# A change to a kernel

A Trainium2 kernel in raw Bass. Each change is traced through the code before it is run; then its result is given, and at the end why.

## The inputs

From the reference program:

~~~python
kernel_name = 'mk_conv_seq_d2_conv_nchw256_8c8d96'
~~~

The reference program's inputs, by name, type and shape:

~~~text
x: float32 [4, 256, 64, 64]
L0_conv_w1: float32 [128, 256, 7, 7]
L0_conv_b1: float32 [128]
L0_conv_w2: float32 [49, 128, 1, 1]
L0_conv_b2: float32 [49]
L1_conv_w1: float32 [64, 256, 1, 1]
L1_conv_g1: float32 [64]
L1_conv_b1: float32 [64]
L1_conv_w2: float32 [64, 64, 3, 3]
L1_conv_g2: float32 [64]
L1_conv_b2: float32 [64]
L1_conv_w3: float32 [256, 64, 1, 1]
L1_conv_g3: float32 [256]
L1_conv_b3: float32 [256]
~~~

## The kernel

This version passes the check below. Parts that the changes do not touch are left out, as marked.

~~~python
from contextlib import ExitStack
import numpy as np
import concourse.bass as bass
from concourse import mybir
F32 = mybir.dt.float32
F32R = mybir.dt.float32r
ALU = mybir.AluOpType
ACT = mybir.ActivationFunctionType
AX_X = mybir.AxisListType.X
P = 128
B, C, H, W = 4, 256, 64, 64
CB = C // P
K = 7
KK = K * K
KP = KK - 1
MID0 = 128
SH, SW = H // 2, W // 2
SPX = SH * SW
HALF = SPX // 2
HR = SH // 2
PAD = K // 2
NT = SH // 4
MID1 = 64
STEPS = 4 * B
EPS = 1e-5
PAIRS = 2 * B
XC = W + 2 * PAD + 2
XLEN = SH * XC + 6
NF = K * KP
BANK = 10 * KP
# ... lines 31 to 58 left out
LAG = 3
# ... lines 60 to 86 left out
def build(nc, x, w1, b1, w2, b2, v1, g1, c1, v2, g2, c2, v3, g3, c3, out):
# ... lines 88 to 91 left out
    with top:
        def sem(name):
            return top.enter_context(nc.semaphore(name))
        def sb(stack, name, shape, dt=F32):
            return stack.enter_context(nc.sbuf_tensor(name, shape, dt))
        ps = top.enter_context(nc.psum_tensor("ps", [P, 8, 512], F32))
        psR = [ps[:, 3, :], ps[:, 4, :]]
# ... lines 99 to 101 left out
        gavg = sb(top, "gavg", [P, P])
        stats1 = sb(top, "stats1", [MID1, 2 * STEPS, 6])
        bn = sb(top, "bn", [P, 8])
# ... lines 105 to 117 left out
        bias = sb(l0r, "bias", [P, BANK])
# ... lines 119 to 131 left out
        v1raw = sb(l0a, "v1raw", [MID1, C])
# ... lines 133 to 140 left out
        xT_hi = sb(l0b, "xT_hi", [P, XT_SLOTS, C], F32R)
        xT_lo = sb(l0b, "xT_lo", [P, XT_SLOTS, C], F32R)
        band_hi = sb(l0b, "band_hi", [P, 4, WIN, SW], F32R)
        band_lo = sb(l0b, "band_lo", [P, 4, WIN, SW], F32R)
        x1 = sb(l0b, "x1", [P, CB, HALF])
        x1_hi = sb(l0b, "x1_hi", [P, CB, HALF], F32R)
        x1_lo = sb(l0b, "x1_lo", [P, CB, HALF], F32R)
        y1 = sb(l0b, "y1", [MID1, 2, HALF])
# ... lines 149 to 152 left out
        raw = sb(l0b, "raw", [P, NT, PXB])
# ... lines 154 to 156 left out
        l1 = ExitStack()
        y = sb(l1, "y", [P, 8, SPX])
        v3_hi = sb(l1, "v3_hi", [P, 2, C], F32R)
        v3_lo = sb(l1, "v3_lo", [P, 2, C], F32R)
        stats = sb(l1, "stats", [P, 16, 6])
        sums = sb(l1, "sums", [P, 8])
        gm = sb(l1, "gm", [P, 16])
# ... lines 164 to 178 stand in the diff
        h1_hi = sb(h1s, "h1_hi", [P, B, 2, SH + 1, SW + 2], F32R)
        h1_lo = sb(h1s, "h1_lo", [P, B, 2, SH + 1, SW + 2], F32R)
        v3raw = sb(h1s, "v3raw", [P, CB, 2, MID1])
        vraw = ExitStack()
        v2raw = sb(vraw, "v2raw", [P, 2, MID1 * 9])
        vraw.close()
        vT = sb(h1s, "vT", [P, C])
        cov = sb(h1s, "cov", [P, P])
        quad = sb(h1s, "quad", [P, C])
# ... lines 188 to 193 stand in the diff
        x1in = sb(l1, "x1in", [P, 7, 4, SPX])
        hT = sb(l1, "hT", [P, 2, 4, 2 * P], F32R)
        l1.close()
        def x1_place(u):
            return y[:, 4:8, :] if u == 6 else x1in[:, (2, 3, 4, 5, 6, 1, None, 0)[u], :, :]
        def out_place(u):
            place = x1_place(u - 1) if u else y[:, 0:4, :]
            return place.rearrange("p i e -> p (i e)").rearrange("p (r c) -> p r c", c=W)
        zeroed, consts, masked = sem("zeroed"), sem("consts"), sem("masked")
        small_loaded, bn_loaded, w1_loaded = sem("small_loaded"), sem("bn_loaded"), [sem(f"w1_loaded{i}") for i in range(3)]
        w2_loaded = sem("w2_loaded")
        bands_zero, edge_done = sem("bands_zero"), sem("edge_done")
        prep_pe, prep_dve = sem("prep_pe"), sem("prep_dve")
        weff_done, whi_done, wf_done, wlo_done = sem("weff_done"), sem("whi_done"), sem("wf_done"), sem("wlo_done")
        v1_hi_done, v1_lo_done = sem("v1_hi_done"), sem("v1_lo_done")
        wmade, wsum_hi_done, wsum_lo_done = sem("wmade"), sem("wsum_hi_done"), sem("wsum_lo_done")
        stage_zero, product_done, staged = sem("stage_zero"), sem("product_done"), sem("staged")
        x_loaded = [sem(f"x_loaded{i}") for i in range(XBUFS)]
        pads_done, a_done, b_done, c_done = sem("pads_done"), sem("a_done"), sem("b_done"), sem("c_done")
        sig_dve, sig_pool, sig_step = sem("sig_dve"), sem("sig_pool"), sem("sig_step")
        sig_hi_done, sig_lo_done, chunk_done = sem("sig_hi_done"), sem("sig_lo_done"), sem("chunk_done")
        comb_done, spilled, add_done = sem("comb_done"), sem("spilled"), sem("add_done")
        max_done, sub_done, exp_done = sem("max_done"), sem("sub_done"), sem("exp_done")
        norm_done, probs_done = sem("norm_done"), sem("probs_done")
        scattered, raw_loaded = [sem("scattered0"), sem("scattered1")], [sem("raw_loaded0"), sem("raw_loaded1")]
        bt_done, band_hi_done, band_lo_done = sem("bt_done"), sem("band_hi_done"), sem("band_lo_done")
        xq_loaded = [sem("xq_loaded0"), sem("xq_loaded1")]
        raw2_loaded = sem("raw2_loaded")
        xq2_loaded = [sem(f"xq2_loaded{i}") for i in range(4)]
        xt_done, xT_hi_done, xT_lo_done = sem("xt_done"), sem("xT_hi_done"), sem("xT_lo_done")
        unit_done, x1_hi_done, x1_done, x1_lo_done = sem("unit_done"), sem("x1_hi_done"), sem("x1_done"), sem("x1_lo_done")
        y_done, yhalf_done, y1_done = sem("y_done"), sem("yhalf_done"), sem("y1_done")
        y1_stat = sem("y1_stat")
        x1_stored, y1_stored = [sem("x1_stored0"), sem("x1_stored1")], [sem("y1_stored0"), sem("y1_stored1")]
# ... lines 228 to 234 stand in the diff
        hT_ps, hT_hi_done, hT_lo_done, gram_done = sem("hT_ps"), sem("hT_hi_done"), sem("hT_lo_done"), sem("gram_done")
        quad_ps, sums_ps = sem("quad_ps"), sem("sums_ps")
        f_done, f_added, f_out = sem("f_done"), sem("f_added"), sem("f_out")
        x1_back = [sem(f"x1_back{u}") for u in range(8)]
        out_stored = sem("out_stored")
        block = top.enter_context(nc.Block())
        def schedule(q):
            conv = q // 2 if q < 2 * PAIRS else None
            first = SLOTS * q
            image = q - LAG if 0 <= q - LAG < STEPS else None
            tail = q - LAG - 1 if 0 <= q - LAG - 1 < STEPS else None
            coming = q - LAG + 1 if 0 <= q - LAG + 1 < STEPS else None
            soft = q // 2 - 1 if q % 2 == 0 and 0 <= q // 2 - 1 < PAIRS else None
            return conv, first, image, tail, coming, soft
        def image_parts(q, part):
            if q == LAG:
# ... lines 251 to 254 left out
        def positions(flat, off, step):
            return bass.AP(tensor=flat.tensor, offset=flat.offset + off,
                           ap=[list(flat.ap[0]), [step, 4 * JN], [4 * JN * step, 8], [1, 2]])
        def packed(flat):
            return flat.rearrange("p (m g b) -> p m g b", g=8, b=2)
        def every_fourth(flat, t):
            return flat[:, 2 * t:2 * t + 8 * SH * JN - 6].rearrange("p (m b) -> p m b", b=2)[:, ::4, :]
# ... lines 262 to 269 left out
        def last_unit(t):
            return max(i for i, (h, tt) in enumerate(UNITS) if tt == t)
# ... lines 272 to 299 left out
        def wait_xT(eng, g, pt):
# ... lines 301 to 307 left out
            if before >= 0:
                eng.wait_ge(unit_done, len(UNITS) * (before // NT) + last_unit(before % NT) + 1)
# ... lines 310 to 357 left out
        def turn_bank_at(kind, g, i):
            return turns[turn_of[kind, g, i]][3]
# ... lines 360 to 382 left out
        PIECES = [(0, 0, HR + 1), (1, 0, HR + 1), (0, HR + 1, SH), (1, HR + 1, SH)] + [(i, 0, SH) for i in range(2, 8)]
        def h1_part(h1, i, a, r0, r1):
            return h1[64 * a:64 * a + 64, i // 2, i % 2, a + r0:a + r1, 1:SW + 1]
        def y_part(i, a, r0, r1):
            return y[64 * a:64 * a + 64, i, r0 * SW:r1 * SW].rearrange("p (r c) -> p r c", c=SW)
# ... lines 388 to 420 left out
        def _(sp):
# ... lines 422 to 517 left out
            def half(q):
# ... lines 519 to 531 left out
                last = q == 2 * PAIRS - 1
# ... lines 533 to 574 left out
            for h in range(2):
                sp.wait_ge(x1_stored[h], 16 * STEPS)
# ... lines 577 to 579 left out
            sp.wait_ge(y1_stat, 2 * STEPS)
            for h in range(2):
                sp.wait_ge(y1_stored[h], 16 * STEPS // 2)
            for u in range(5):
                load_x1(u)
            sp.wait_ge(c2_done, 16)
# ... lines 586 to 590 left out
            sp.wait_ge(bn_dve, BN3_READ)
# ... lines 592 to 596 left out
        def _(pool):
# ... lines 598 to 607 left out
            pool.memset(bias[:, :], 0.0).then_inc(consts, 1)
# ... lines 609 to 617 left out
            def signal(k):
# ... lines 619 to 625 left out
                pool.tensor_tensor(whole[:, k % TBUFS, :].rearrange("p (m b) -> p m b", b=2), two[:, :, 1, :], two[:, :, 0, :],
                                   ALU.add if point == ONE else ALU.subtract).then_inc(sig_pool, 1)
# ... lines 628 to 631 left out
            def c_of(i):
                pool.wait_ge(b_done, i + 1)
                n = SH * XC // 2
                for j in range(2):
# ... lines 636 to 638 left out
                    pool.tensor_tensor(a, b, a, ALU.subtract).then_inc(c_done, 1)
# ... lines 640 to 664 left out
            for k in range(NCHUNK):
                slot(k)
            pool.wait_ge(chunk_done, NCHUNK)
            pool.wait_ge(sig_lo_done, NCHUNK)
            for t in (v2_hi, v2_lo, v3_hi, v3_lo):
                pool.memset(t[:, :, :].bitcast(F32), 0.0).then_inc(corners, 1)
            pool.wait_ge(corners, 4)
# ... lines 672 to 690 stand in the diff
            for i in range(8):
                pool.wait_ge(centered, 2 * i + 2)
                pool.tensor_tensor(h2_lo[:, i, :], y[:, i, :], h2_hi[:, i, :].bitcast(F32), ALU.subtract
                                   ).then_inc(h2_lo_done, 1)
        @block.scalar
        def _(act):
            def copy(dst, src):
                return act.activation(dst, src, ACT.Copy)
# ... lines 699 to 701 left out
            for kb in range(CB):
                copy(v1pack[:, kb, 0:MID1], psXT[:, kb * MID1:(kb + 1) * MID1]).then_inc(v1_hi_done, 1)
            act.wait_ge(consts, 11)
            def sig_hi(k):
# ... lines 706 to 708 left out
                copy(split(k, 0), positions(whole[:, k % TBUFS, :], 0, 2)).then_inc(sig_hi_done, 1)
            def whole_hi(i):
                cb, j = divmod(i, len(WHOLES))
                act.wait_ge(wmade, MADE[6] * cb + WHOLE_AT[j])
                copy(w_hi[:, cb, WHOLES[j], :], wsum[:, i % 3, :]).then_inc(wsum_hi_done, 1)
            def stage_copy(i):
# ... lines 715 to 717 left out
                copy(stage(i)[0:64 + KP, :], stage_ps(i)[0:64 + KP, :]).then_inc(staged, 1)
            def column(i):
                cb, v = divmod(i, K)
                act.wait_ge(weff_done, i + 1)
                if v in DIRECT:
                    copy(taps_of(w_hi[:, cb, DIRECT[v], :]), column_ps(i)).then_inc(whi_done, 1)
                if cb:
                    act.wait_ge(wmade, MADE[3] if v <= 3 else MADE[6])
                copy(taps_of(wf[:, v, :]), column_ps(i)).then_inc(wf_done, 1)
# ... lines 727 to 761 left out
            def x_hi(g, h):
# ... lines 763 to 765 left out
                for cb in range(CB):
                    copy(x1_of(g, h)[1][:, cb, :], psX(g, h)[cb]).then_inc(x1_hi_done, 1)
            def x_out(g, h):
                if g >= DRAIN:
                    act.wait_ge(x1_stored[h], 16 * g)
                elif h == 1 and g < DRAIN - 1:
                    act.wait_ge(x1_stored[0], 16 * (g + 1))
                elif h == 0 and g:
                    act.wait_ge(x1_stored[1], 16 * g)
                for cb in range(CB):
                    if late(g, h):
                        act.wait_ge(x1_lo_done, 4 * g + 2 * h + cb + 1)
                    copy(x1_of(g, h)[0][:, cb, :], psX(g, h)[cb]).then_inc(x1_done, 1)
                act.wait_ge(x1_done, 4 * g + 2 * h + 2)
                act.dma_start(x1_dram[g][:, :, h * HALF:(h + 1) * HALF].rearrange("b p e -> p b e"),
                              x1_of(g, h)[0][:, :, :]).then_inc(x1_stored[h], 16)
            def xT(g, pt):
                act.wait_ge(xt_done, x_count(g, pt))
                wait_xT(act, g, pt)
                copy(xT_pair(g, pt)[0], turn_bank("x", g, pt).rearrange("p (t c) -> p t c", c=C)).then_inc(xT_hi_done, 1)
            def bandhi(g, t):
                act.wait_ge(bt_done, NT * g + t + 1)
                wait_slot(act, g, t)
                lo, hi = band_cols(t)
                copy(by_fours(band_at(g, t)[0][:, band_rows(t), :]), window_of(turn_bank("band", g, t)[:, lo:hi])).then_inc(band_hi_done, 1)
            def yhalf(g, h):
                act.wait_ge(y_done, 2 * g + h + 1)
                if g > DRAIN:
                    act.wait_ge(y1_stored[g % 2], 16 * (g // 2))
                elif 0 < g < DRAIN:
                    act.wait_ge(y1_stored[(g - 1) % 2], 16 * ((g + 1) // 2))
                copy(y1_of(g)[:, h, :], turn_bank("proj", g, h)[MID1:P, :]).then_inc(yhalf_done, 1)
            def exponentials(s):
                act.wait_ge(sub_done, s + 1)
                act.activation(probs[:, :, :, 0], smx[:, 1, :].rearrange("p (w r) -> p w r", r=4), ACT.Exp, scale=-1.0).then_inc(exp_done, 1)
# ... lines 801 to 839 left out
            def half(q):
                conv, first, image, tail, coming, soft = schedule(q)
                for part in range(2 * SLOTS + 1):
                    if part == 0 and tail is not None:
                        x_hi(tail, 1)
                        x_out(tail, 1)
                    if part == 6 and tail is not None:
                        yhalf(tail, 1)
                    if image is not None:
                        for i in image_parts(q, part):
                            image_part(image, i)
                    if part == 6 and soft is not None:
                        exponentials(soft)
                    if part % 2 and conv is not None and 1 < first + part // 2 < NCHUNK - RING + 2:
# ... lines 854 to 869 left out
                between(g)
            def prepare(parts):
                act.wait_ge(corners, 4)
                act.wait_ge(vt_done, 2)
                for a in parts:
                    rows = slice(64 * a, 64 * a + 64)
# ... lines 876 to 917 stand in the diff
                    act.wait_ge(c2_copied, 16)
                act.activation(y[:, i, :], y[:, i, :], ACT.Relu, bias=shift[:, 1:2], scale=scale[:, 1:2],
                               accum_out=sums[:, i:i + 1]).then_inc(relu2, 1)
                if i:
                    for k in (2 * i - 2, 2 * i - 1):
# ... lines 923 to 929 stand in the diff
                if u == 0:
                    act.wait_ge(hT_ps, 16)
                    act.wait_ge(h2_lo_done, 8)
                else:
                    act.wait_ge(f_out, 4 * u)
                for k in range(4):
                    h, a = divmod(k, 2)
                    act.wait_ge(f_added, 4 * u + k + 1)
                    act.activation(out_place(u)[:, 32 * h + a:32 * h + 32:2, :].rearrange("p r (c b) -> p b r c", b=2),
                                   x1_place(u)[:, 2 * a:2 * a + 2, h * HALF:(h + 1) * HALF].rearrange("p b (r c) -> p b r c", c=SW),
                                   ACT.Relu, bias=shift[:, 2 + cb:3 + cb]).then_inc(f_out, 1)
        @block.tensor
        def _(pe):
            def mm3(dst, l_hi, l_lo, r_hi_, r_lo_, first, last, **kw):
                pe.matmul(dst, l_hi, r_hi_, start=first, stop=False, **kw)
                pe.matmul(dst, l_hi, r_lo_, start=False, stop=False, **kw)
                return pe.matmul(dst, l_lo, r_hi_, start=False, stop=last, **kw)
            def product(i, lo, hi):
# ... lines 948 to 950 left out
                for e in range(2):
                    to = stage_ps(i)[64 * e:64 * e + KP, P * e:4 * P].rearrange("p (t c) -> p t c", c=P)
                    mm = pe.matmul(to[:, :, lo:hi], w2T[:, :],
                                   w1raw[:, kb, lo:hi, v + K * e:KK:2 * K].rearrange("m c t -> m t c"), start=True, stop=True)
                return mm
            def turned(i):
# ... lines 957 to 961 left out
                for t in range(4):
                    n = 64 + KP if t else KP
                    mm = pe.transpose(psW[i % 4][:, P * (3 - t):P * (3 - t) + n], stage(i)[0:n, P * t:P * t + P], ident[0:n, 0:n])
                mm.then_inc(weff_done, 1)
# ... lines 966 to 974 left out
            for kb in range(CB):
                pe.transpose(psXT[:, kb * MID1:(kb + 1) * MID1], v1raw[:, kb * P:(kb + 1) * P],
                             ident[0:MID1, 0:MID1]).then_inc(prep_pe, 1)
# ... lines 978 to 998 left out
            def conv_part(k, part):
# ... lines 1000 to 1028 left out
                for q, rho in todo[:cut] if part == 0 else todo[cut:]:
# ... lines 1030 to 1032 left out
                    mm = mm3(ps[:, bank_of(s, point), KP * rho:KP * rho + NF], hi, lo, w_hi[:, cb, w, :], w_lo[:, cb, w, :],
                             (cb, q, rho) == (0, 0, 0), (cb, q, rho) == (CB - 1, len(taps) - 1, 3), skip_group_check=True)
                if part == 1:
                    mm.then_inc(chunk_done, 1)
            def band_T(g, t):
# ... lines 1038 to 1044 left out
                for i in range(3):
                    tile = t - 1 + i
                    if 0 <= tile < NT:
                        src = raw_of(g, tile)[:, (2 - i) * P:(3 - i) * P]
                        mm = pe.transpose(bank[:, i * P:(i + 1) * P], src, ident[:, :])
                mm.then_inc(bt_done, 1)
            def x_T(g, pt):
# ... lines 1052 to 1060 left out
                for t in range(2):
                    for kb in range(CB):
                        mm = pe.transpose(bank[:, t * C + kb * P:t * C + (kb + 1) * P],
                                          src[:, kb, 4 * t:4 * t + 4, g % 2::2], ident[:, :])
                mm.then_inc(xt_done, 1)
            def unit(g, i):
# ... lines 1067 to 1080 left out
                for cb in range(CB):
                    cols = slice(cb * P, (cb + 1) * P)
                    mm = mm3(psX(g, h)[cb][:, (lo - HR * h) * SW:(hi - HR * h) * SW],
# ... lines 1084 to 1086 left out
            def proj(g, h):
                bank = take_bank(pe, "proj", g, h)
                for cb in range(CB):
                    pe.wait_ge(x1_hi_done, 4 * g + 2 * h + cb + 1)
                    pe.wait_ge(x1_lo_done, 4 * g + 2 * h + cb + 1)
                    for j, r in enumerate(x1_of(g, h)[1:3]):
                        mm = pe.matmul(bank, v1pack[:, cb, :], r[:, cb, :],
# ... lines 1094 to 1189 left out
            def prepare():
                pe.wait_ge(v_loaded, 16 * 4)
                pe.wait_ge(x1_lo_done, 4 * STEPS - 2)
                pe.wait_ge(x1_done, 4 * STEPS - 2)
                for k in range(2):
                    for t in range(6 - 3 * k):
                        mm = pe.transpose(psR[k][:, t * MID1:(t + 1) * MID1], v2raw[0:MID1, :, 6 * k + t::9],
                                          ident[0:MID1, 0:MID1])
                    if k == 1:
                        for cb in range(CB):
                            mm = pe.transpose(psR[1][:, C + cb * P:C + (cb + 1) * P], v3raw[:, cb, :, :], ident[:, :])
                    mm.then_inc(vt_done, 1)
            for q in range(2 * PAIRS):
                half(q)
            for g in range(DRAIN, STEPS):
# ... lines 1205 to 1218 stand in the diff
            pe.wait_ge(vT_done, 2)
            pe.wait_ge(borders, 8)
            for k in C2_ORDER:
# ... lines 1222 to 1227 stand in the diff
                    if n1 == 0 and b == 0:
                        pe.wait_ge(h1_lo_done, 4 * h + 2 * (xb % 2) + 2)
                    elif k % 4 == 0:
                        pe.wait_ge(h1_lo_done, 4 * n1 + 2 * (xb % 2) + 6)
                    r0, c0 = HR * h + t // 3, 1 + xb // 2
                    src = n1, xb % 2, slice(r0, r0 + HR), slice(c0, c0 + SW)
                    mm = mm3(ps[:, k % 8, :], v2_hi[:, t, :], v2_lo[:, t, :],
                             h1_hi[:, src[0], src[1], src[2], src[3]], h1_lo[:, src[0], src[1], src[2], src[3]],
                             i == 0, i == 5)
                mm.then_inc(c2_done, 1)
            def warm(count):
# ... lines 1239 to 1248 stand in the diff
                if k >= 4:
                    pe.wait_ge(hT_lo_done, k - 3)
                for t in range(4):
                    at = h * HALF + t * P
                    mm = pe.transpose(hT_bank(k)[:, t * P:(t + 1) * P], y[:, i, at:at + P], ident[:, :])
                mm.then_inc(hT_ps, 1)
            def gram(k):
                pe.wait_ge(hT_hi_done, k + 1)
                pe.wait_ge(hT_lo_done, k + 1)
                for t in range(4):
                    mm = pe.matmul(ps[:, 2, 0:2 * P], hT[:, k % 2, t, 0:P], hT[:, k % 2, t, :], start=(k, t) == (0, 0), stop=(k, t) == (15, 3))
                mm.then_inc(gram_done, 1)
            for k in range(16):
                hT_of(k)
                if k >= 2:
# ... lines 1264 to 1294 stand in the diff
            def minus(dst, a, b):
                return dve.tensor_tensor(dst, a, b, ALU.subtract)
            for i in range(4):
                dve.memset(stage_ps(i), 0.0).then_inc(stage_zero, 1)
            dve.wait_ge(prep_pe, 1)
            dve.tensor_copy(edge[:, 6:7], psU[:, 0:1]).then_inc(edge_done, 1)
            dve.wait_ge(edge_done, 1)
            minus(w2T[:, :], psU[:, 1:KK], edge[:, 6:7].to_broadcast([P, KP])).then_inc(prep_dve, 1)
            dve.wait_ge(consts, 11)
            dve.wait_ge(small_loaded, 48)
            dve.tensor_copy(b1bc[:, :], b1s[:, 0:1].to_broadcast([P, P])).then_inc(prep_dve, 1)
            minus(b2row[:, :], b2raw[:, 1:KK], b2raw[:, 0:1].to_broadcast([1, KP])).then_inc(prep_dve, 1)
            for i, cols in enumerate((ident[:, 14::16], ident[:, 0::16], ident[:, 0:16], ident[:, P - 16:P],
                                      ident[:, 15::16], ident[:, 1::16])):
                dve.tensor_reduce(edge[:, i:i + 1], cols, AX_X, ALU.add).then_inc(edge_done, 1)
            dve.wait_ge(edge_done, 7)
            dve.tensor_tensor(edge[:, 0:2], edge[:, 0:2], edge[:, 4:6], ALU.add).then_inc(edge_done, 1)
            dve.wait_ge(edge_done, 8)
            dve.tensor_scalar(edge[:, 0:4], edge[:, 0:4], -1.0, 1.0, ALU.mult, ALU.add).then_inc(edge_done, 1)
            dve.wait_ge(edge_done, 9)
            for f in range(4):
                if f < PAD:
                    dve.tensor_copy(inside[:, f, 0:PAD - f], edge[:, 2:3].to_broadcast([P, PAD - f])).then_inc(edge_done, 1)
                if f:
                    dve.tensor_copy(inside[:, f, K - f:K], edge[:, 3:4].to_broadcast([P, f])).then_inc(edge_done, 1)
            dve.wait_ge(edge_done, 15)
            dve.wait_ge(v1_hi_done, 2)
            for kb in range(CB):
                minus(v1pack[:, kb, MID1:P], psXT[:, kb * MID1:(kb + 1) * MID1],
                      v1pack[:, kb, 0:MID1].bitcast(F32)).then_inc(v1_lo_done, 1)
            dve.wait_ge(prep_pe, 4)
            dve.tensor_copy(bias[:, 3 * KP:7 * KP].rearrange("p (r k) -> p r k", k=KP),
                            psB.unsqueeze(1).to_broadcast([P, 4, KP])).then_inc(prep_dve, 1)
            counted = [0]
            def filter_op(out, factor, a, b):
                if counted[0]:
                    dve.wait_ge(wmade, counted[0])
                dve.scalar_tensor_tensor(out=out, in0=a, scalar=factor, in1=b, op0=ALU.mult, op1=ALU.add).then_inc(wmade, 1)
                counted[0] += 1
            def direct_lo(cb, v):
# ... lines 1335 to 1337 left out
                minus(taps_of(w_lo[:, cb, w, :]), column_ps(i), taps_of(w_hi[:, cb, w, :]).bitcast(F32)).then_inc(wlo_done, 1)
            def filter_lo(i):
# ... lines 1340 to 1342 left out
                minus(w_lo[:, cb, w, :], wsum[:, i % 3, :], w_hi[:, cb, w, :].bitcast(F32)).then_inc(wsum_lo_done, 1)
# ... lines 1344 to 1362 left out
            def signal(k):
# ... lines 1364 to 1371 left out
                def make(factor, a, b, done):
                    dve.scalar_tensor_tensor(out=dst, in0=a, scalar=factor, in1=b, op0=ALU.mult, op1=ALU.add).then_inc(done, 1)
# ... lines 1374 to 1384 left out
            def a_of(i):
# ... lines 1386 to 1388 left out
                flat = xflat(i)
                dve.scalar_tensor_tensor(out=flat[:, 0:n], in0=flat[:, 0:n], scalar=-2.0, in1=flat[:, 2:n + 2],
                                         op0=ALU.mult, op1=ALU.add).then_inc(a_done, 1)
            def b_of(i):
# ... lines 1393 to 1396 left out
                dve.scalar_tensor_tensor(out=pairs2.rearrange("p (m c) -> p m c", c=4), in0=a, scalar=-0.25, in1=b,
                                         op0=ALU.mult, op1=ALU.add).then_inc(b_done, 1)
            def c_of(i):
                dve.wait_ge(b_done, i + 1)
                a, b = (xflat(i)[:, o:o + SH * XC] for o in (0, 4))
                minus(a, b, a).then_inc(c_done, 2)
# ... lines 1403 to 1484 left out
            def x_lo(g, h):
                for cb in range(CB):
# ... lines 1487 to 1489 left out
                    minus(x1_of(g, h)[2][:, cb, :], psX(g, h)[cb], x1_of(g, h)[1][:, cb, :].bitcast(F32)).then_inc(x1_lo_done, 1)
            def xT(g, pt):
# ... lines 1492 to 1494 left out
                minus(lo, turn_bank("x", g, pt).rearrange("p (t c) -> p t c", c=C), hi.bitcast(F32)).then_inc(xT_lo_done, 1)
            def bandlo(g, t):
                dve.wait_ge(band_hi_done, NT * g + t + 1)
# ... lines 1498 to 1502 left out
            def y_out(g, h):
                dve.wait_ge(yhalf_done, 2 * g + h + 1)
                dve.tensor_tensor(y1_of(g)[:, h, :], turn_bank("proj", g, h)[0:MID1, :], y1_of(g)[:, h, :], ALU.add).then_inc(y1_done, 1)
                dve.wait_ge(y1_done, 2 * g + h + 1)
                dve.bn_stats(stats1[:, 2 * g + h, :], y1_of(g)[:, h, :]).then_inc(y1_stat, 1)
# ... lines 1508 to 1537 left out
            def half(q):
# ... lines 1539 to 1545 left out
                for part in range(2 * SLOTS + 1):
# ... lines 1547 to 1559 left out
                    if part == 2 and tail is not None:
                        x_lo(tail, 1)
                    if conv is not None:
                        for i in combos.get(part, ()):
                            combine(conv, i)
                    if part == 4 and soft is not None:
                        softmax_top(soft)
                    if part == 7 and soft is not None:
                        softmax_end(soft)
                    if conv is not None and part < 2 * SLOTS:
# ... lines 1570 to 1583 left out
            def drain(g):
# ... lines 1585 to 1590 left out
                bandlo(g, 5)
                if g > DRAIN:
                    xT(g, 3)
                x_lo(g, 0)
                bandlo(g, 6)
                bandlo(g, 7)
                if g + 1 < STEPS:
                    between(g)
            def prepare(a):
                dve.wait_ge(v_hi_done, 4 * a + 4)
                dve.wait_ge(vT_done, a + 1)
                rows = slice(64 * a, 64 * a + 64)
                for k in range(3 * a, 3 * a + 3):
                    (lo, ty), (hi, _) = v2_blocks(v2_lo)[k], v2_blocks(v2_hi)[k]
                    minus(lo, v2_of(rows, ty), hi.bitcast(F32)).then_inc(v_lo_done, 1)
                minus(v3_lo[rows, a, :], psR[1][rows, C:2 * C], v3_hi[rows, a, :].bitcast(F32)).then_inc(v_lo_done, 1)
            for q in range(2 * PAIRS):
# ... lines 1608 to 1668 stand in the diff
                dve.tensor_scalar(y[:, i, :], y[:, i, :], gm[:, 2:3], None, ALU.subtract).then_inc(centered, 1)
                dve.wait_ge(centered, 2 * i + 1)
                dve.tensor_copy(h2_hi[:, i, :], y[:, i, :]).then_inc(centered, 1)
                if i:
                    for k in (2 * i - 2, 2 * i - 1):
                        hT_lo(k)
            link(dve.tensor_reduce(gm[:, 3:4], sums[:, :], AX_X, ALU.add))
            link(dve.tensor_scalar(gm[:, 14:15], gm[:, 3:4], 2.0 / (B * H * W), gm[:, 2:3], ALU.mult, ALU.subtract))
            link(dve.tensor_scalar(gm[:, 0:2], gm[:, 14:15].to_broadcast([P, 2]), 0.5, None, ALU.mult))
            for k in (14, 15):
                hT_lo(k)
            dve.wait_ge(cov_zero, 1)
# ... lines 1681 to 1699 stand in the diff
                if m % 4 == 0:
                    dve.wait_ge(x1_back[u], 16)
                dve.wait_ge(f_done, m + 1)
# ... lines 1703 to 1711 stand in the diff
    import concourse.bacc as bacc
    from concourse.bass_utils import run_bass_kernel_spmd
    nc = bacc.Bacc("TRN2", target_bir_lowering=False, num_devices=1, dynamic_dma_scratch_size=1024)
    arrays, args = {}, []
    for name in _INS:
        a = np.ascontiguousarray(inputs[name])
        arrays[f"in_{name}"] = a
        args.append(nc.dram_tensor(f"in_{name}", a.shape, mybir.dt.from_np(a.dtype), kind="ExternalInput").ap())
    args.append(nc.dram_tensor("out_0", (B, C, H, W), F32, kind="ExternalOutput").ap())
# ... lines 1721 to 1723 left out
~~~

## The check

Each version is built for the chip and then run in the instruction-level simulator with its race detector on. The run must end, and the outputs must be finite and agree with the reference within bounds. A version can fail by a data race, a semaphore race, a deadlock, NaN or inf, wrong values, a read of memory that it has not written, or a refusal by the build. The simulator fills memory that was never written with NaN and refuses most reads of bytes that still belong to an earlier tile. The race detector takes semaphore waits and drains, with what follows from them, as order. Queue order serves between TensorE's matmuls and transposes, except in the row-tile case below; on another engine it does not order a compute instruction's write after an earlier compute instruction's read, whatever the distance. It also counts as data races, when nothing orders them, two engines on one PSUM bank and 32-partition quadrant, reads included; two matmuls from different row tiles of one tiling mode into one bank and quadrant; and two Pool instructions in which different Q7 cores both read or both write the same 16 partitions, the cores being counted from each operand's start partition. A wait on an engine's compute instruction covers its earlier compute instructions. Most reads of SBUF or PSUM bytes last written under another tensor's name are refused, padding included.

## Change 1, to the kernel above

~~~diff
--- before.py
+++ after.py
@@ -164,15 +164,16 @@
         mv = sb(l1, "mv", [P, 16])
         scale = sb(l1, "scale", [P, 4])
         shift = sb(l1, "shift", [P, 4])
+        eps = sb(l1, "eps", [P, 1])
         l0d = ExitStack()
         xq2 = sb(l0d, "xq2", [P, 4, CB, 8, W])
         xT2_hi = sb(l0d, "xT2_hi", [P, NT, C], F32R)
         xT2_lo = sb(l0d, "xT2_lo", [P, NT, C], F32R)
         band2_hi = sb(l0d, "band2_hi", [P, NT, WIN, SW], F32R)
         band2_lo = sb(l0d, "band2_lo", [P, NT, WIN, SW], F32R)
-        x1_2 = sb(l0d, "x1_2", [P, CB, HALF])
         x1_2_hi = sb(l0d, "x1_2_hi", [P, CB, HALF], F32R)
         x1_2_lo = sb(l0d, "x1_2_lo", [P, CB, HALF], F32R)
+        x1_2 = sb(l0d, "x1_2", [P, CB, HALF])
         y1_2 = sb(l0d, "y1_2", [MID1, 2, HALF])
         l0d.close()
         h1s = ExitStack()
@@ -188,6 +189,7 @@
         rest = sb(h1s, "rest", [P, 2 * MID1 * 9 - 2 * C - P])
         v2_hi = sb(h1s, "v2_hi", [P, 6, P], F32R)
         v2_lo = sb(h1s, "v2_lo", [P, 6, P], F32R)
+        z = sb(h1s, "z", [P, 2, SPX])
         h1s.close()
         h2_hi = sb(l1, "h2_hi", [P, 8, SPX], F32R)
         h2_lo = sb(l1, "h2_lo", [P, 8, SPX], F32R)
@@ -228,7 +230,7 @@
         v_loaded = sem("v_loaded")
         y_loaded, borders, corners, vt_done, v_hi_done, v_lo_done = sem("y_loaded"), sem("borders"), sem("corners"), sem("vt_done"), sem("v_hi_done"), sem("v_lo_done")
         bn_dve, bn_pe, bn_act = sem("bn_dve"), sem("bn_pe"), sem("bn_act")
-        relu1, h1_hi_done, h1_lo_done = sem("relu1"), sem("h1_hi_done"), sem("h1_lo_done")
+        eps_set, z_done, h1_hi_done, h1_lo_done = sem("eps_set"), sem("z_done"), sem("h1_hi_done"), sem("h1_lo_done")
         relu2, h2_lo_done = sem("relu2"), sem("h2_lo_done")
         c2_done, c2_copied, c2_stat = sem("c2_done"), sem("c2_copied"), sem("c2_stat")
         vT_done, center_done, cov_zero, centered = sem("vT_done"), sem("center_done"), sem("cov_zero"), sem("centered")
@@ -672,19 +674,19 @@
             pool.wait_ge(unit_done, len(UNITS) * STEPS)
             pool.wait_ge(y_done, 2 * STEPS)
             done = 0
-            for t in (h1_hi, h1_lo):
-                if t is h1_lo:
+            for t, n1 in ((h1_hi, slice(0, B)), (h1_lo, slice(0, B // 2)), (h1_lo, slice(B // 2, B))):
+                if done == 8:
                     pool.wait_ge(x1_stored[1], 16 * STEPS)
                     pool.wait_ge(y1_stored[1], 16 * STEPS // 2)
                     pool.wait_ge(y1_stat, 2 * STEPS)
                 for a, e in ((1, 0), (0, SH)):
                     if done:
                         pool.wait_ge(borders, done)
-                    pool.memset(t[64 * a:64 * a + 64, :, :, e, 1:SW + 1].bitcast(F32), 0.0).then_inc(borders, 1)
+                    pool.memset(t[64 * a:64 * a + 64, n1, :, e, 1:SW + 1].bitcast(F32), 0.0).then_inc(borders, 1)
                     done += 1
                 pool.wait_ge(borders, done)
                 for e in (0, SW + 1):
-                    pool.memset(t[:, :, :, :, e:e + 1].bitcast(F32), 0.0).then_inc(borders, 1)
+                    pool.memset(t[:, n1, :, :, e:e + 1].bitcast(F32), 0.0).then_inc(borders, 1)
                 done += 2
             pool.wait_ge(vt_done, 2)
             pool.memset(cov[:, :], 0.0).then_inc(cov_zero, 1)
@@ -876,42 +878,50 @@
                     for dst, ty in v2_blocks(v2_hi)[3 * a:3 * a + 3]:
                         copy(dst, v2_of(rows, ty)).then_inc(v_hi_done, 1)
                     copy(v3_hi[rows, a, :], psR[1][rows, C:2 * C]).then_inc(v_hi_done, 1)
-                    copy(vT[rows, :], psR[1][rows, C:2 * C]).then_inc(vT_done, 1)
+            def keep_vT(a):
+                rows = slice(64 * a, 64 * a + 64)
+                copy(vT[rows, :], psR[1][rows, C:2 * C]).then_inc(vT_done, 1)
             for q in range(2 * PAIRS):
                 half(q)
             for g in range(DRAIN, STEPS):
                 drain(g)
+            act.wait_ge(eps_set, 1)
+            act.activation(mv[:, 14:15], eps[:, :], ACT.Sqrt)
             x_hi(STEPS - 1, 1)
             prepare((0,))
+            keep_vT(0)
             yhalf(STEPS - 1, 1)
             x_out(STEPS - 1, 1)
             prepare((1,))
-            def root(i, k):
+            act.wait_ge(bn_pe, 1)
+            act.activation(mv[:, 8:10], ps[:, 6, 0:1].to_broadcast([P, 2]), ACT.Sqrt, bias=eps[:, :], scale=2.0).then_inc(bn_act, 1)
+            keep_vT(1)
+            def root(k, var):
                 act.wait_ge(bn_dve, k)
-                act.activation(mv[:, 8:10], mv[:, 6:8], ACT.Sqrt).then_inc(bn_act, 1)
-            root(1, BN1_ROOT)
-            act.wait_ge(bn_dve, BN1_END)
+                act.activation(mv[:, 8:10], var, ACT.Sqrt, bias=eps[:, :]).then_inc(bn_act, 1)
             act.wait_ge(y_loaded, 16 * (STEPS - LAG))
             act.wait_ge(unit_done, len(UNITS) * STEPS)
+            act.wait_ge(bn_dve, BN1_END)
             for n, (i, r0, r1) in enumerate(PIECES):
                 if i == 6:
                     for h in range(2):
                         act.wait_ge(y1_stored[h], 16 * STEPS // 2)
-                part = y[:, i, r0 * SW:r1 * SW]
-                act.activation(part, part, ACT.Relu, bias=shift[:, 0:1], scale=scale[:, 0:1]).then_inc(relu1, 1)
-                act.wait_ge(relu1, n + 1)
                 for a in range(2):
-                    copy(h1_part(h1_hi, i, a, r0, r1), y_part(i, a, r0, r1)).then_inc(h1_hi_done, 1)
+                    rows = slice(64 * a, 64 * a + 64)
+                    act.activation(h1_part(h1_hi, i, a, r0, r1), y_part(i, a, r0, r1), ACT.Relu,
+                                   bias=shift[rows, 0:1], scale=scale[rows, 0:1]).then_inc(h1_hi_done, 1)
             act.wait_ge(h1_lo_done, 2 * len(PIECES))
             for n, k in enumerate(C2_ORDER):
                 act.wait_ge(c2_done, n + 1)
+                if k == 15:
+                    act.wait_ge(c2_stat, 16)
                 copy(y[:, k // 2, (k % 2) * HALF:(k % 2 + 1) * HALF], ps[:, k % 8, :]).then_inc(c2_copied, 1)
             def hT_hi(k):
                 act.wait_ge(hT_ps, k + 1)
                 if k >= 2:
                     act.wait_ge(gram_done, k - 1)
                 copy(hT[:, k % 2, :, 0:P], hT_bank(k).rearrange("p (t c) -> p t c", c=P)).then_inc(hT_hi_done, 1)
-            root(2, BN2_ROOT)
+            root(BN2_ROOT, mv[:, 5:6].to_broadcast([P, 2]))
             act.wait_ge(bn_dve, BN2_END)
             for i in range(8):
                 if i == 0:
@@ -923,7 +933,7 @@
                         hT_hi(k)
             for k in (14, 15):
                 hT_hi(k)
-            root(3, BN3_ROOT)
+            root(BN3_ROOT, gm[:, 12:14])
             act.wait_ge(bn_dve, BN3_END)
             for u in range(8):
                 cb = u % 2
@@ -1205,14 +1215,13 @@
                 drain(g)
             prepare()
             proj(STEPS - 1, 1)
-            def average(k, col):
-                pe.wait_ge(bn_dve, k)
-                pe.matmul(ps[:, 7, 0:1], gavg[:, :], mv[:, col:col + 1], start=True, stop=True).then_inc(bn_pe, 1)
             pe.wait_ge(bn_dve, BN1_STAT)
-            pe.matmul(ps[:, 7, 0:2], gavg[0:MID1, :], mv[0:MID1, 0:2], start=True, stop=True).then_inc(bn_pe, 1)
             pe.wait_ge(band_lo_done, NT * STEPS)
-            spare = [b for b in (turn_bank_at("band", STEPS - 1, t) for t in (NT - 1, NT - 2)) if b != 7][0]
-            for i in range(14):
+            pe.matmul(ps[:, 6, 0:1], gavg[0:MID1, :], mv[0:MID1, 1:2], start=True, stop=True).then_inc(bn_pe, 1)
+            pe.matmul(ps[:, 7, 0:1], gavg[0:MID1, :], mv[0:MID1, 0:1], start=True, stop=True).then_inc(bn_pe, 1)
+            spare = [turn_bank_at("band", STEPS - 1, t) for t in (NT - 1, NT - 2)]
+            spare = [b for b in spare + [2, 5] if b not in (6, 7)][0]
+            for i in range(11):
                 pe.matmul(ps[:, spare, 0:P], ident[:, :], ident[:, :], start=True, stop=True)
             pe.wait_ge(v_lo_done, 8)
             pe.wait_ge(v_hi_done, 8)
@@ -1222,6 +1231,8 @@
                 n1, b, h = k // 4, (k // 2) % 2, k % 2
                 if k >= 8:
                     pe.wait_ge(c2_copied, C2_ORDER.index(k - 8) + 1)
+                if k == 8:
+                    pe.wait_ge(borders, 12)
                 taps = sorted(range(6), key=lambda t: (b + t % 3 - 1) % 2)
                 for i, t in enumerate(taps):
                     xb = b + t % 3 - 1
@@ -1239,10 +1250,11 @@
                 for i in range(count):
                     pe.matmul(ps[:, 3, :], v2_hi[:, 0, :], v2_hi[:, 0:4, :].rearrange("p t m -> p (t m)"), start=True, stop=True)
             pe.wait_ge(c2_copied, 12)
-            warm(10)
-            average(BN2_MEAN, 0)
-            average(BN2_VAR, 4)
-            warm(16)
+            warm(4)
+            pe.wait_ge(c2_copied, 15)
+            pe.wait_ge(bn_dve, BN2_MEAN)
+            pe.matmul(ps[:, 6, 0:2], gavg[:, :], mv[:, 0:2], start=True, stop=True).then_inc(bn_pe, 1)
+            warm(13)
             def hT_of(k):
                 i, h = divmod(k, 2)
                 pe.wait_ge(centered, 2 * i + 2)
@@ -1264,31 +1276,32 @@
                     gram(k - 2)
             gram(14)
             gram(15)
-            def last(m):
+            def last(m, images=(0, 1)):
                 u, h, a = m // 4, (m // 2) % 2, m % 2
                 n, cb = u // 2, u % 2
                 if m == 3:
                     pe.wait_ge(bn_dve, BN3_READ)
                 elif m >= 4:
                     pe.wait_ge(f_added, m - 3)
-                for b in range(2):
+                for b in images:
                     sub = 2 * n + b
                     pe.wait_ge(centered, 2 * sub + 2)
                     pe.wait_ge(h2_lo_done, sub + 1)
                     mm = mm3(f_banks(m)[:, b, :], v3_hi[:, a, cb * P:(cb + 1) * P], v3_lo[:, a, cb * P:(cb + 1) * P],
                              h2_hi[:, sub, h * HALF:(h + 1) * HALF], h2_lo[:, sub, h * HALF:(h + 1) * HALF], True, True)
-                mm.then_inc(f_done, 1)
-            last(0)
+                if b == 1:
+                    mm.then_inc(f_done, 1)
+            last(0, (0,))
             pe.wait_ge(bn_dve, BN3_COV)
             pe.wait_ge(vT_done, 2)
             pe.matmul(ps[:, 3, 0:C], cov[:, :], vT[:, :], start=True, stop=True).then_inc(quad_ps, 1)
-            last(1)
+            last(0, (1,))
             pe.wait_ge(bn_dve, BN3_QUAD)
             for cb in range(CB):
                 pe.matmul(ps[:, 3, C + 2 * cb:C + 2 * cb + 2], vT[:, cb * P:(cb + 1) * P], gm[:, 0:2], start=True, stop=True)
                 mm = pe.matmul(ps[:, 3, C + 4 + cb:C + 5 + cb], quad[:, cb * P:(cb + 1) * P], gm[:, 15:16], start=True, stop=True)
             mm.then_inc(sums_ps, 1)
-            for m in range(2, 32):
+            for m in range(1, 32):
                 last(m)
         @block.vector
         def _(dve):
@@ -1608,61 +1621,89 @@
                 half(q)
             for g in range(DRAIN, STEPS):
                 drain(g)
+            done = [0]
+            def mark(op):
+                done[0] += 1
+                op.then_inc(bn_dve, 1)
+            def link(op):
+                mark(op)
+                dve.wait_ge(bn_dve, done[0])
+            def fold(t, rows, n):
+                link(dve.bn_aggr(mv[rows, 0:2], t[:, 0:n, :].rearrange("p k e -> p (k e)")))
+                mark(dve.memset(t[:, n - 1, 3:4], float(n * HALF)))
+                mark(dve.tensor_copy(t[:, n - 1, 4:5], mv[rows, 0:1]))
+                mark(dve.tensor_scalar(t[:, n - 1, 5:6], mv[rows, 1:2], float(n * HALF), None, ALU.mult))
+            def total(t, rows, n):
+                dve.wait_ge(bn_dve, done[0])
+                link(dve.bn_aggr(mv[rows, 0:2], t[:, :, :].rearrange("p k e -> p (k e)")[:, 6 * n - 3:]))
+            dve.memset(eps[:, :], EPS).then_inc(eps_set, 1)
+            dve.wait_ge(y1_stat, 2 * STEPS - 2)
+            fold(stats1, slice(0, MID1), 2 * STEPS - 2)
             y_out(STEPS - 1, 0)
             x_lo(STEPS - 1, 1)
             y_out(STEPS - 1, 1)
-            done = [0]
-            def link(op):
-                done[0] += 1
-                op.then_inc(bn_dve, 1)
-                dve.wait_ge(bn_dve, done[0])
             def hT_lo(k):
                 dve.wait_ge(hT_hi_done, k + 1)
                 if k >= 2:
                     dve.wait_ge(gram_done, k - 1)
                 minus(hT[:, k % 2, :, P:2 * P], hT_bank(k).rearrange("p (t c) -> p t c", c=P), hT[:, k % 2, :, 0:P].bitcast(F32)
                       ).then_inc(hT_lo_done, 1)
-            def affine(i, width, var, mean, gamma, beta, roots):
-                link(dve.tensor_scalar(mv[:, 6:8], var, EPS, None, ALU.add))
+            def affine(i, width, minus_mean, gamma, beta, roots):
+                link(dve.tensor_tensor(mv[:, 12:12 + width], minus_mean, gamma, ALU.mult))
                 dve.wait_ge(bn_act, roots)
                 sc, sh = scale[:, i:i + width], shift[:, i:i + width]
                 link(dve.reciprocal(mv[:, 10:12], mv[:, 8:10]))
-                link(dve.tensor_tensor(sc, mv[:, 10:10 + width], gamma, ALU.mult))
-                link(dve.tensor_tensor(mv[:, 12:12 + width], mean, sc, ALU.mult))
-                link(dve.tensor_tensor(sh, beta, mv[:, 12:12 + width], ALU.subtract))
-            def norm(i, pes):
-                link(dve.bn_aggr(mv[:, 0:2], stats[:, :, :].rearrange("p k e -> p (k e)")))
-                dve.wait_ge(bn_pe, pes)
-                link(dve.tensor_copy(mv[:, 2:3], ps[:, 7, 0:1]))
-                link(dve.tensor_tensor(mv[:, 3:4], mv[:, 0:1], mv[:, 2:3], ALU.subtract))
-                link(dve.scalar_tensor_tensor(out=mv[:, 4:5], in0=mv[:, 3:4], scalar=mv[:, 3:4], in1=mv[:, 1:2],
-                                              op0=ALU.mult, op1=ALU.add))
-                dve.wait_ge(bn_pe, pes + 1)
-                link(dve.tensor_copy(mv[:, 5:6], ps[:, 7, 0:1]))
-                affine(i, 1, mv[:, 5:6].to_broadcast([P, 2]), mv[:, 2:3], bn[:, 2 * i:2 * i + 1],
-                       bn[:, 2 * i + 1:2 * i + 2], i + 1)
+                mark(dve.tensor_tensor(sc, mv[:, 10:10 + width], gamma, ALU.mult))
+                for j in range(width):
+                    mark(dve.scalar_tensor_tensor(out=sh[:, j:j + 1], in0=mv[:, 12 + j:13 + j], scalar=mv[:, 10 + j:11 + j],
+                                                  in1=beta[:, j:j + 1], op0=ALU.mult, op1=ALU.add))
+                dve.wait_ge(bn_dve, done[0])
             dve.wait_ge(y1_stat, 2 * STEPS)
-            link(dve.bn_aggr(mv[0:MID1, 0:2], stats1[:, :, :].rearrange("p k e -> p (k e)")))
+            total(stats1, slice(0, MID1), 2 * STEPS - 2)
             dve.wait_ge(bn_loaded, 16 * 12)
+            prepare(0)
+            dve.wait_ge(bn_pe, 2)
+            link(dve.tensor_scalar(mv[:, 2:3], ps[:, 7, 0:1], -2.0, None, ALU.mult))
+            affine(0, 1, mv[:, 2:3], bn[:, 0:1], bn[:, 1:2], 1)
+            dve.wait_ge(y_loaded, 16 * (STEPS - LAG))
+            for n, (i, r0, r1) in enumerate(PIECES):
+                if i == 4:
+                    for h in range(2):
+                        dve.wait_ge(x1_stored[h], 16 * STEPS)
+                if i == 6:
+                    for h in range(2):
+                        dve.wait_ge(y1_stored[h], 16 * STEPS // 2)
+                if n > 1:
+                    dve.wait_ge(h1_lo_done, 2 * n - 2)
+                flat = z[:, n % 2, 0:(r1 - r0) * SW]
+                dve.tensor_scalar(flat, y[:, i, r0 * SW:r1 * SW], scale[:, 0:1], shift[:, 0:1], ALU.mult, ALU.add).then_inc(z_done, 1)
+                if n == 0:
+                    prepare(1)
+                dve.wait_ge(z_done, n + 1)
+                for a in range(2):
+                    dve.wait_ge(h1_hi_done, 2 * n + a + 1)
+                    dve.scalar_tensor_tensor(out=h1_part(h1_lo, i, a, r0, r1),
+                                             in0=flat[64 * a:64 * a + 64, :].rearrange("p (r c) -> p r c", c=SW), scalar=0.0,
+                                             in1=h1_part(h1_hi, i, a, r0, r1).bitcast(F32), op0=ALU.max, op1=ALU.subtract
+                                             ).then_inc(h1_lo_done, 1)
             dve.tensor_scalar(gm[:, 2:3], bn[:, 3:4], 0.0, None, ALU.max).then_inc(center_done, 1)
             dve.memset(gm[:, 15:16], 1.0 / (B * H * W)).then_inc(center_done, 1)
-            prepare(0)
-            dve.wait_ge(bn_pe, 1)
-            link(dve.tensor_scalar(mv[:, 2:4], ps[:, 7, 0:2], 2.0, None, ALU.mult))
-            affine(0, 1, mv[:, 3:4].to_broadcast([P, 2]), mv[:, 2:3], bn[:, 0:1], bn[:, 1:2], 1)
-            prepare(1)
-            dve.wait_ge(x1_stored[0], 16 * STEPS)
-            dve.wait_ge(x1_stored[1], 16 * STEPS)
-            dve.wait_ge(y1_stored[1], 16 * STEPS // 2)
-            for n, (i, r0, r1) in enumerate(PIECES):
-                for a in range(2):
-                    dve.wait_ge(h1_hi_done, 2 * n + a + 1)
-                    minus(h1_part(h1_lo, i, a, r0, r1), y_part(i, a, r0, r1), h1_part(h1_hi, i, a, r0, r1).bitcast(F32)).then_inc(h1_lo_done, 1)
             for n, k in enumerate(C2_ORDER):
-                dve.wait_ge(c2_copied, n + 1)
-                dve.bn_stats(stats[:, k, :], y[:, k // 2, (k % 2) * HALF:(k % 2 + 1) * HALF]).then_inc(c2_stat, 1)
+                if k < 15:
+                    dve.wait_ge(c2_copied, n + 1)
+                    dve.bn_stats(stats[:, k, :], y[:, k // 2, (k % 2) * HALF:(k % 2 + 1) * HALF]).then_inc(c2_stat, 1)
+            dve.wait_ge(c2_stat, 15)
+            fold(stats, slice(0, P), 15)
+            dve.wait_ge(c2_done, 16)
+            dve.bn_stats(stats[:, 15, :], ps[:, 7, :]).then_inc(c2_stat, 1)
             dve.wait_ge(c2_stat, 16)
-            norm(1, 2)
+            total(stats, slice(0, P), 15)
+            dve.wait_ge(bn_pe, 3)
+            link(dve.tensor_tensor(mv[:, 3:4], mv[:, 0:1], ps[:, 6, 0:1], ALU.subtract))
+            link(dve.scalar_tensor_tensor(out=mv[:, 5:6], in0=mv[:, 3:4], scalar=mv[:, 3:4], in1=ps[:, 6, 1:2],
+                                          op0=ALU.mult, op1=ALU.add))
+            link(dve.tensor_scalar(mv[:, 2:3], ps[:, 6, 0:1], -1.0, None, ALU.mult))
+            affine(1, 1, mv[:, 2:3], bn[:, 2:3], bn[:, 3:4], 2)
             dve.wait_ge(center_done, 2)
             for i in range(8):
                 dve.wait_ge(relu2, i + 1)
@@ -1681,19 +1722,21 @@
             dve.wait_ge(gram_done, 16)
             for a in range(2):
                 rows = slice(64 * a, 64 * a + 64)
-                link(dve.tensor_copy(cov[rows, 64 * a:64 * a + 64], ps[rows, 2, 64 * a:64 * a + 64]))
+                mark(dve.tensor_copy(cov[rows, 64 * a:64 * a + 64], ps[rows, 2, 64 * a:64 * a + 64]))
+            dve.wait_ge(bn_dve, done[0])
             for a in range(2):
                 rows, cols = slice(64 * a, 64 * a + 64), slice(64 * a, 64 * a + 64)
                 part = cov[rows, cols]
-                link(dve.scalar_tensor_tensor(out=part, in0=ps[rows, 2, P + 64 * a:P + 64 * a + 64], scalar=2.0, in1=part,
+                mark(dve.scalar_tensor_tensor(out=part, in0=ps[rows, 2, P + 64 * a:P + 64 * a + 64], scalar=2.0, in1=part,
                                               op0=ALU.mult, op1=ALU.add))
             dve.wait_ge(quad_ps, 1)
             link(dve.tensor_tensor(quad[:, :], ps[:, 3, 0:C], vT[:, :], ALU.mult))
             dve.wait_ge(sums_ps, 1)
-            link(dve.tensor_copy(gm[:, 4:10], ps[:, 3, C:C + 6]))
+            link(dve.tensor_copy(gm[:, 4:8], ps[:, 3, C:C + 4]))
             link(dve.tensor_tensor(gm[:, 10:12], gm[:, 4:8:2], gm[:, 4:8:2], ALU.mult))
-            link(dve.tensor_tensor(gm[:, 12:14], gm[:, 8:10], gm[:, 10:12], ALU.subtract))
-            affine(2, 2, gm[:, 12:14], gm[:, 5:8:2], bn[:, 4:6], bn[:, 6:8], 3)
+            link(dve.tensor_tensor(gm[:, 12:14], ps[:, 3, C + 4:C + 6], gm[:, 10:12], ALU.subtract))
+            link(dve.tensor_scalar(gm[:, 8:10], gm[:, 5:8:2], -1.0, None, ALU.mult))
+            affine(2, 2, gm[:, 8:10], bn[:, 4:6], bn[:, 6:8], 3)
             for m in range(32):
                 u, h, a = m // 4, (m // 2) % 2, m % 2
                 cb = u % 2
@@ -1703,9 +1746,9 @@
                 part = x1_place(u)[:, 2 * a:2 * a + 2, h * HALF:(h + 1) * HALF]
                 dve.scalar_tensor_tensor(out=part, in0=f_banks(m), scalar=scale[:, 2 + cb:3 + cb], in1=part,
                                          op0=ALU.mult, op1=ALU.add).then_inc(f_added, 1)
-BN1_STAT, BN1_ROOT, BN1_END = 1, 3, 7
-BN2_MEAN, BN2_VAR, BN2_ROOT, BN2_END = 8, 11, 13, 17
-BN3_COV, BN3_QUAD, BN3_READ, BN3_ROOT, BN3_END = 24, 25, 26, 29, 33
+BN1_STAT, BN1_END = 5, 10
+BN2_MEAN, BN2_ROOT, BN2_END = 15, 17, 22
+BN3_COV, BN3_QUAD, BN3_ROOT, BN3_READ, BN3_END = 29, 30, 33, 33, 39
 _INS = ["x", "L0_conv_w1", "L0_conv_b1", "L0_conv_w2", "L0_conv_b2", "L1_conv_w1", "L1_conv_g1", "L1_conv_b1",
         "L1_conv_w2", "L1_conv_g2", "L1_conv_b2", "L1_conv_w3", "L1_conv_g3", "L1_conv_b3"]
 def kernel(**inputs):
~~~

### Trace

1. The hunks in order.
- New `eps` [P,1] in `l1`; `x1_2` moves behind `x1_2_lo`; new `z` [P,2,SPX] at the end of `h1s`.
- `relu1` goes; `eps_set` and `z_done` come.
- Pool: border memsets in three passes, `borders` ends at 12; the store waits move to `done == 8`.
- ScalarE: `keep_vT` split off; a warm-up Sqrt; root 1 reads bank 6; Relu writes `h1_hi` directly; `c2_stat` wait at k == 15; `root` takes `eps`.
- TensorE: BN1 averages to banks 6 and 7; `borders` 12 at k == 8; BN2 average to bank 6; `last(0)` split.
- VectorE: `mark`, `link`, `fold`, `total`, new `affine`, `z` pieces, BN2 and BN3 rewritten.
- New BN constants.

2. `bn_dve` counts. `fold` gives 1 to 4, `total` 5 (BN1_STAT). The −2 mean is 6; `affine` width 1 adds 4, reaching 10 (BN1_END). Second `fold` 11 to 14, `total` 15 (BN2_MEAN), `mv[:, 3:4]` 16, `mv[:, 5:6]` 17 (BN2_ROOT), 18, `affine` 19 to 22 (BN2_END). Three `gm` links 23 to 25, `cov` 26 to 29 (BN3_COV), `quad` 30, copy 31, square 32, the last bank 3 read 33 (BN3_ROOT, BN3_READ), 34, `affine` width 2 adds 5, reaching 39. Every constant matches.

3. Layout. `l0d` and `h1s` both start after `eps`. Bytes per partition: `xq2` 4·2·8·64·4 = 16384; `xT2_hi`, `xT2_lo` 8192 each, total 32768. The bands take 2·8·WIN·32·4 = 2048·WIN; WIN is left out. One `h1` tensor is 4·2·33·34·4 = 35904; `h1_lo` spans 35904 to 71808, its first half (n1 0,1) ending at 53856. If bands end at E, `x1_2_hi/lo` take E to E+8192, `x1_2` to E+12288, `y1_2` to E+16384. The old code's `x1_stored` waits guarded `h1_lo`, not `h1_hi`. Pass two now clears the first half without them, which needs E+8192 ≥ 53856, so WIN ≥ 7; pass three's waits covering `y1_2` fit WIN up to about 11. A window of 7 taps over 4 rows suggests 10, yet the line is left out. For WIN = 10: E = 53248, `x1_2_hi` 53248 to 57344, `x1_2` 61440 to 65536. The first half then overlaps only `x1_2_hi`, read by `proj` (`y_done` = 2·STEPS) and `x_lo`, whose result `proj` waits on. The reorder is what closes this.

4. `z`. After `h1_lo`: `v3raw` 1024, `vT` 1024, `cov` 512, `quad` 1024, `rest` 2048, `v2_hi/lo` 6144, ending at 83584; `z` runs to 91776. `h2_hi`, `h2_lo` take 0 to 65536; `x1in` slot 0 is 65536 to 81920, slot 1 is 81920 to 98304. Does a reload land on `z`? `x1_place` maps u = 0..4 to slots 2 to 6, which start at 98304; slot 1 is u = 5, loaded after `sp.wait_ge(c2_done, 16)`, which follows all `h1_lo_done`. No growth of the total, since `x1in` ends higher. Earlier tenants of those bytes in the l0 stacks are left out; the first `z` write follows BN1 and `y_loaded`.

5. `eps` shifts later tensors slightly and aliases l0 bytes; it is set after VectorE's drains. ScalarE reads it after `eps_set`. The warm-up writes `mv[:, 14:15]`, which nothing reads. Who used those bytes under l0 is not printed; `mv[0:64, 0:2]` and `eps` are now written before `y_out(STEPS - 1, 0)`, earlier than before.

6. `fold` arithmetic. With n = 30 it aggregates chunks 0 to 29, after `y1_stat` 30, then writes count 30·512, mean and variance·count into the second triple of chunk 29. `total` reads from 6n − 3 = 177: that triple and chunks 30, 31. The memset follows `link` on the read. For `stats`, n = 15, from 87. The Trainium skill does not say the `bn_stats` layout; the result also depends on `bn_aggr` weighting triples by unequal counts (15360 against 256), which it does not say either.

7. Banks 6 and 7 at BN1. TensorE writes after `bn_dve` 5, which follows `y_out(15, 1)`, hence `yhalf_done` 32 and ScalarE's earlier copies, plus `band_lo_done`. ScalarE's `x_out(15, 1)` reads `psX` after `yhalf`; which banks `psX` holds is left out. Bank 6 is read by ScalarE (`bn_pe` 1), bank 7 by VectorE (`bn_pe` 2): separate banks. The conv's later write to bank 6 follows `h1_lo_done`, hence `h1_hi_done`, after the Sqrt.

8. `psR[1]`, bank 4. VectorE `prepare(0)` reads rows 0:64 after `vT_done` 1 and `v_hi_done` 4, while ScalarE part 1 reads rows 64:128: other quadrants for bank 4. `prepare(1)` waits `vT_done` 2, issued after the Sqrt, which needs only `bn_pe` 1. TensorE's `v_lo_done` 8 wait comes after both matmuls, so no cycle forms. The fallback `spare` bank 2 or 5 depends on `turns`, left out.

9. Pieces. `z` slot n % 2 is rewritten after `h1_lo_done` 2n − 2, which covers piece n − 2's reads (2n − 3, 2n − 2). The largest flat is 1024 = SPX. Inputs `flat[64a:]` and `h1_part` start at the same partition, and `bias=shift[rows]` matches. `lo = max(z, 0) − hi` differs from ScalarE's fused rounding by an ulp at most. `y` stays unchanged until `h1_lo_done` 20. `h1_lo` second half starts at i = 4, where `x1_stored` is awaited; `y1_stored` only at i = 6. Piece i = 6 starts at 35904 + 6·4488 = 62832; i = 5 ends there, below `y1_2` at 65536 for WIN = 10.

10. Borders. TensorE waits 8 before n1 0,1 and 12 at k == 8, assuming k = 8 leads the upper half of `C2_ORDER`. Increments 7 and 8: pass three waits `borders` 8 before adding, so 8 is met one way. Pool's pass-three waits need stores only.

11. BN2. VectorE reads bank 7 after `c2_done` 16; ScalarE's k = 15 copy waits `c2_stat` 16. The earlier stats need `c2_copied` up to 15, fine if 15 is last. The bank 6 matmul waits `c2_copied` 15, covering k = 14. `gavg` on `mv[:, 0:2]` gives the mean and the averaged variance; variance plus (m − M)² is right for two equal halves. Each instruction has one PSUM input. `mv[:, 8:10]` rewrites follow `bn_dve` 17. `hT_bank` is unseen; `hT_of` waits `centered`, after BN2_END. ScalarE's bank 7 copy precedes `relu2`.

12. BN3. `cov` marks touch disjoint rows with a wait between loops. `f_done` still counts one per m. `last(3)` waits 33 before bank 3 is reused. `gm[:, 8:10]` is written while ScalarE reads 12:14, disjoint. The shift is −mean·γ·rstd + β.

13. No printed line gives a certain fault. The riskiest new access is pass two's clearing of `h1_lo` over old `l0d` bytes, closed by `pool.wait_ge(y_done, 2 * STEPS)` with the moved `x1_2`. A race through unseen banks and the `bn_aggr` weighting rank next. The forecast is a pass.

Verdict before the run: it passes the check (chance of passing: 66 in 100).

### Result

The version passed the check. It also gave the right result on a Trainium2 chip.

## Why change 1 passed

A near version failed with a data race:

~~~text
PsumBankConflict: PSUM bank conflict (core 0): Activation READ(ps) and the earlier DVE READ(ps) both use PSUM bank 7, partitions 0-31, and nothing orders them: the earlier instruction is DVE instruction #760 and engine Activation is only synchronized with DVE instructions through #755.
Prior Instruction I-11293 : DVE TensorScalarPtr wait:S[bn_pe]>=1 out=[dt.float32@mv_set+2:[[16, 128], [1, 1]]] in=[dt.float32@ps_set+3584:[[4096, 128], [1, 1]], -2] op0=AluOpType.mult reverse0=False op1=AluOpType.bypass reverse1=False apply_transpose=False is_tensor_scalar_addr=False is_scalar_tensor_tensor=False is_tensor_tensor_scan=False negate_second_output=False  update:S[bn_dve]++1
[cut]
~~~

From that version to this one (the hunks that bear on the fault; 4 others are left out):

~~~diff
--- before.py
+++ after.py
@@ -895,5 +895,5 @@
             prepare((1,))
             act.wait_ge(bn_pe, 1)
-            act.activation(mv[:, 8:10], ps[:, 7, 1:2].to_broadcast([P, 2]), ACT.Sqrt, bias=eps[:, :], scale=2.0).then_inc(bn_act, 1)
+            act.activation(mv[:, 8:10], ps[:, 6, 0:1].to_broadcast([P, 2]), ACT.Sqrt, bias=eps[:, :], scale=2.0).then_inc(bn_act, 1)
             keep_vT(1)
             def root(k, var):
@@ -1215,7 +1217,9 @@
             proj(STEPS - 1, 1)
             pe.wait_ge(bn_dve, BN1_STAT)
-            pe.matmul(ps[:, 7, 0:2], gavg[0:MID1, :], mv[0:MID1, 0:2], start=True, stop=True).then_inc(bn_pe, 1)
             pe.wait_ge(band_lo_done, NT * STEPS)
-            spare = [b for b in (turn_bank_at("band", STEPS - 1, t) for t in (NT - 1, NT - 2)) if b != 7][0]
+            pe.matmul(ps[:, 6, 0:1], gavg[0:MID1, :], mv[0:MID1, 1:2], start=True, stop=True).then_inc(bn_pe, 1)
+            pe.matmul(ps[:, 7, 0:1], gavg[0:MID1, :], mv[0:MID1, 0:1], start=True, stop=True).then_inc(bn_pe, 1)
+            spare = [turn_bank_at("band", STEPS - 1, t) for t in (NT - 1, NT - 2)]
+            spare = [b for b in spare + [2, 5] if b not in (6, 7)][0]
             for i in range(11):
                 pe.matmul(ps[:, spare, 0:P], ident[:, :], ident[:, :], start=True, stop=True)
@@ -1658,5 +1663,5 @@
             dve.wait_ge(bn_loaded, 16 * 12)
             prepare(0)
-            dve.wait_ge(bn_pe, 1)
+            dve.wait_ge(bn_pe, 2)
             link(dve.tensor_scalar(mv[:, 2:3], ps[:, 7, 0:1], -2.0, None, ALU.mult))
             affine(0, 1, mv[:, 2:3], bn[:, 0:1], bn[:, 1:2], 1)
~~~

The place where the near version broke is BN1. The change moves the square root onto a direct ScalarE read of PSUM, while VectorE still reads the averaged mean from PSUM.

In the near version one matmul wrote `ps[:, 7, 0:2]`. ScalarE read `ps[:, 7, 1:2]` and VectorE read `ps[:, 7, 0:1]`, both released by `bn_pe` 1, with no wait between them. The message names the VectorE side: I-11293, `wait:S[bn_pe]>=1`, factor -2, at `ps_set+3584`, which is 7·512, bank 7. The ScalarE instruction is cut off; in the lines shown, that Sqrt is the only ScalarE read that the repair moves off bank 7.

The rule comes from the message and from the Trainium skill, "PSUM — Partial Sum Buffer". Two engines on one bank and 32-partition quadrant collide, reads against reads and disjoint columns included. On the chip this raises an error and readers can get wrong data. No chip run of the near version is shown.

This version splits the matmul. The variance goes to `ps[:, 6, 0:1]` and the Sqrt reads only that bank after `act.wait_ge(bn_pe, 1)`. The mean goes to `ps[:, 7, 0:1]` and VectorE reads it after `dve.wait_ge(bn_pe, 2)`. The VectorE read stays in bank 7 in both versions; moving the ScalarE read out of that bank is what protects it. The `not in (6, 7)` filter keeps the filler matmuls off both banks.

The trace in hindsight. The forecast was right. Step 7 decided it: ScalarE reads bank 6 and VectorE bank 7. Step 13 ranked the `h1_lo` clearing above bank conflicts, though the near failure was a bank conflict.

Step 3 is false in "overlaps only `x1_2_hi`". At WIN = 10 that half spans 35904 to 53856 and also covers band bytes up to 53248; `pool.wait_ge(unit_done, len(UNITS) * STEPS)` likely orders those.

Step 10 is false in "need stores only": before pass three Pool also waits `pool.wait_ge(y1_stat, 2 * STEPS)`, which VectorE's `bn_stats` raises. That wait closes no cycle, since those statistics come before BN1. Step 9's "by an ulp at most" has no support: if VectorE rounds the product before the add, the two results can differ by many ulps of a small sum where product and shift nearly cancel. The check shows only that the outputs stay within bounds.

Steps 3 and 9 rested on a guessed WIN, steps 10 and 11 on `C2_ORDER`, and steps 4, 5, 7 and 8 on left-out tenants and banks. The pass settles these for the race detector. The right result on the chip settles step 6's doubt on unequal `bn_aggr` counts for these inputs.

To carry over. When a change lets ScalarE read a PSUM result directly while VectorE reads a neighbouring column after the same semaphore, check that the two reads fall in different banks or quadrants, or that one waits on the other. Disjoint columns of one bank and quadrant still collide.
